# A change to a kernel

A Trainium2 kernel in raw Bass. Each change is traced through the code before it is run; then its result is given, and at the end why.

## The kernel

This version passes the check below. Parts that the changes do not touch are left out, as marked.

~~~python
import concourse.bass as bass
from concourse import mybir
from contextlib import ExitStack
N_EDGES = 206250
EDGE_TILES = 20
F32 = mybir.dt.float32
I32 = mybir.dt.int32
ALU = mybir.AluOpType
ACT = mybir.ActivationFunctionType
AX = mybir.AxisListType
def build(nc, x, src, dst, dst_row, efT, W1, b1, W2, b2, Wa1, ba1, Wa2, ba2, Wu1, bu1, Wu2, bu2, out):
    N, D = x.shape
    DE, C = efT.shape
    U = W2.shape[0]
    E = N_EDGES
    P = 128
    H2 = 2 * U
    U1 = U + 1
    TG = EDGE_TILES
    GE = TG * P
    NG = -(-C // GE)
    LAST = NG - 1
    TQ = 4
    NQ = TG // TQ
    TL = (C - LAST * GE) // P
    DUP = C - E
    WIN = P - DE
    NT = -(-N // P)
    NP = NT * P
    LT = N - (NT - 1) * P
    NBT = 4
    NB = NT // NBT
    NPAIR = (NT + 1) // 2
    UT = 8
    UB = NT // UT
    RING = 6
    ACT_ODD = 6
# ... lines 38 to 40 left out
    PIECES = [(0, 4 * NBT), (4 * NBT, 8 * NBT), (8 * NBT, NT)]
    EPS = 1e-5
    LOW = -3.0e38
    p_tab = nc.dram_tensor("p_tab", (N, H2), F32).ap()
    q_tab = nc.dram_tensor("q_tab", (N, H2), F32).ap()
    ctx = ExitStack()
    with ctx:
        def sb(name, shape, dt=F32):
            return ctx.enter_context(nc.sbuf_tensor(name, shape, dt))
        def sem(name):
            return ctx.enter_context(nc.semaphore(name))
        def flat(t):
            return t[:].rearrange("p a b -> p (a b)")
# ... lines 54 to 56 left out
        ones = sb("ones", [P, P])
# ... lines 58 to 76 left out
        base_i = sb("base_i", [1, NG], I32)
# ... lines 78 to 81 left out
        last_neg = sb("last_neg", [P, 1])
        wsum = sb("wsum", [P, 2])
        zp = sb("zp", [P, 1])
# ... lines 85 to 97 left out
        hot = sb("hot", [P, TG * WIN])
        comb = sb("comb", [P, 2, TG * P])
        s2 = sb("s2", [P, 2, TG, 2 * U1])
# ... lines 101 to 108 left out
        neg_max = sb("neg_max", [P, NG])
        fade = sb("fade", [P, 2])
        v = sb("v", [P, TG, U1])
        acc = sb("acc", [U1, NP])
        ref = sb("ref", [U1, NP])
        zall = sb("zall", [P, 1])
        rz = sb("rz", [P, 1])
        s2_all = s2[:].rearrange("p a t u -> p (a t u)")
        dst_i = s2_all[:, 0:C // P].bitcast(I32)
        rows = s2_all[:, C // P:C // P + RING * NBT * H2].rearrange("p (a t u) -> p a t u", a=RING, t=NBT)
        xc = flat(p_rows)[:, 0:2 * NPAIR * D].rearrange("p (t d) -> p t d", d=D)
        sq = flat(comb)[:, 0:NT * D].rearrange("p (t d) -> p t d", d=D)
        su = flat(p_rows)[:, 0:2 * UT * D].rearrange("p (a n) -> p a n", a=2)
        y = s2_all[:, 0:2 * UT * D].rearrange("p (a t d) -> p a t d", a=2, t=UT)
        hot_g = s2[:, 1].rearrange("p t u -> p (t u)")[:, 0:TG * P].rearrange("p (t n) -> p t n", t=TG)
        bank = [ctx.enter_context(nc.psum_tensor(f"bank{i}", [P, 512], F32)) for i in range(8)]
        ps_z = bank[0:NQ]
        ps_small = bank[5]
        ps_part = bank[6]
        ps_w = ps_small[:, 2 * P:2 * P + TG]
        iota_c = bank[7][:, 0:P]
        wa2c = bank[7][:, P:P + U]
        bu2c = bank[7][:, 2 * P:2 * P + D]
        ps_hT = bank[0:2]
        ps_p = [[bank[2], bank[3]], [bank[4], bank[6]]]
        ps_ww = bank[5]
        ps_u = [bank[3], bank[4], bank[0], bank[1], bank[2]]
        ps_zall = bank[0][:, 0:1]
        ps_y = [bank[6], bank[7]]
        (zeroed, blank, ident_ok, const_ok, w_ld, w_ld2, first_ld, x_ok, low_ok, dve_step) = (
            sem(n) for n in ("zeroed", "blank", "ident_ok", "const_ok", "w_ld", "w_ld2", "first_ld", "x_ok", "low_ok", "dve_step"))
        xc_ok, sq_ok, std_ok, ww_done, ww_ok, scale_ok = (
            sem(n) for n in ("xc_ok", "sq_ok", "std_ok", "ww_done", "ww_ok", "scale_ok"))
        x_ld = [sem(f"x_ld{h}") for h in range(len(PIECES))]
        (base_ok, baseB_done, baseB_ok, var_ok, hn_ok, hT_done, h_ok, p_done, p_act, p_dve, q_done, q_ok) = (
            sem(n) for n in ("base_ok", "baseB_done", "baseB_ok", "var_ok", "hn_ok", "hT_done", "h_ok",
                             "p_done", "p_act", "p_dve", "q_done", "q_ok"))
        row_st = [sem(f"row_st{i}") for i in range(RING)]
        ef_ld = [sem("ef_ld0"), sem("ef_ld1")]
        src_ld = [sem("src_ld0"), sem("src_ld1")]
        dst_ld, dst_b_ld = sem("dst_ld"), sem("dst_b_ld")
        win_ld = [sem("win_ld0"), sem("win_ld1")]
        gath = [[sem(f"gath{a}{q}") for q in range(NQ)] for a in range(2)]
        (row_ok, rel_ok, hot_ok, abs_ok, comb_ok) = (sem(n) for n in ("row_ok", "rel_ok", "hot_ok", "abs_ok", "comb_ok"))
        (z_done, z_ok, silu_ok, s_ok, lg_ok, qmax_ok, qmaxB_ok, top_ok, negm_ok) = (
            sem(n) for n in ("z_done", "z_ok", "silu_ok", "s_ok", "lg_ok", "qmax_ok", "qmaxB_ok", "top_ok", "negm_ok"))
        (w_ok, wm_ok, v_ok, part_done, acc_ok, ref_ok) = (
            sem(n) for n in ("w_ok", "wm_ok", "v_ok", "part_done", "acc_ok", "ref_ok"))
        (bad_ok, misfit_ok, flag_ok) = (sem(n) for n in ("bad_ok", "misfit_ok", "flag_ok"))
        (ws_ok, zp_ok, refx_ok, scaled_ok, zall_done, zall_ok, rz_ok) = (
            sem(n) for n in ("ws_ok", "zp_ok", "refx_ok", "scaled_ok", "zall_done", "zall_ok", "rz_ok"))
# ... lines 160 to 167 left out
        g_acc0, g_dve, g_silu, g_rel = sem("g_acc0"), sem("g_dve"), sem("g_silu"), sem("g_rel")
        g_zp, g_zall, g_zsum, g_rz, g_scale = (sem("g_" + n) for n in ("zp", "zall", "zsum", "rz", "scale"))
        def wait(eng, s, n):
            if not (isinstance(n, int) and n <= 0):
                eng.wait_ge(s, n)
        def groups(eng, body):
            for g in range(NG):
                body(g, g % 2)
        def tiles_of(b):
            return NBT if b < NB else 1
        def units(b):
            return UT if b < UB else 1
        def rows_of(b):
            return P if b < UB else U
        def by_act(b):
            return 2 * max(0, min(b + 1, ACT_ODD)) + max(0, b + 1 - ACT_ODD)
        def by_dve(b):
            return max(0, min(b + 1, NB) - ACT_ODD)
        def written_before(i):
            return 16 * (i // RING)
        def rows_stored(eng, fills):
            for k in range(RING):
                eng.wait_ge(row_st[k], 16 * len(range(k, fills, RING)))
        def is_last(g):
            return isinstance(g, int) and g == LAST
        def following(g):
            return tuple(g + k if not isinstance(g, int) or g + k <= LAST else None for k in (1, 2))
        def tiles(g):
            return TL if is_last(g) else TG
        def per(a, g, n):
            return (g - a) * (n // 2) + n
        def halves(t):
            return t.rearrange("p (t h u) -> p t h u", t=TQ, h=2)
        def silu_rows(a, q):
            return s2[:, a, q * TQ:(q + 1) * TQ, :].rearrange("p t (h u) -> p t h u", h=2)[:, :, :, 0:U]
        def load_window(eng, g, a):
            node = eng.value_load(base_i[0:1, bass.ds(g, 1)], min_val=0, max_val=N - WIN)
            eng.dma_start(q_win[0:WIN, a, :], q_tab[bass.ds(node, WIN), :]).then_inc(win_ld[a], 16)
        def load_ef(eng, g, a, s):
            T = tiles(g)
            eng.dma_start(comb[WIN:P, a, 0:T * P], efT[:, bass.ds(g * GE, T * P)]).then_inc(s, 16)
        def load_dst_b(eng, g):
            T = tiles(g)
            eng.dma_start(dst_b[:, 0:T * P], dst_row[:, bass.ds(g * GE, T * P)].broadcast_to([WIN, T * P])).then_inc(dst_b_ld, 16)
        x_t = x[0:(NT - 1) * P, :].rearrange("(t p) d -> p t d", p=P)
        p_t = p_tab[0:(NT - 1) * P, :].rearrange("(t p) d -> p t d", p=P)
        q_t = q_tab[0:(NT - 1) * P, :].rearrange("(t p) d -> p t d", p=P)
        out_t = out[0:(NT - 1) * P, :].rearrange("(t p) d -> p t d", p=P)
        WS = 16 * (2 * 2 + 4 + 2 + 3 + 1 + 4)
        block = ctx.enter_context(nc.Block())
        @block.sync
        def _(sp):
# ... lines 220 to 224 left out
            with nc.allow_non_contiguous_dma(reason="one dst of each group"):
                sp.dma_start(first_i[:, 0:LAST], dst_row[:, 0:LAST * GE].rearrange("a (g e) -> a g e", e=GE)[:, :, 0]).then_inc(first_ld, 16)
            sp.dma_start(first_i[:, LAST:NG], dst_row[:, LAST * GE:LAST * GE + 1]).then_inc(first_ld, 16)
            sp.dma_start(src_all[:, 0:TG], src[:, 0:TG]).then_inc(src_ld[0], 16)
            sp.dma_start(src_all[:, TG:C // P], src[:, TG:C // P]).then_inc(src_ld[1], 16)
            sp.dma_start(dst_i, dst).then_inc(dst_ld, 16)
            load_dst_b(sp, 0)
            for a in range(2):
                sp.dma_start(q_win[WIN:P, a, 0:U], W1[2 * D:2 * D + DE, :]).then_inc(w_ld2, 16)
                sp.dma_start(q_win[WIN:P, a, U:H2], Wa1[2 * D:2 * D + DE, :]).then_inc(w_ld2, 16)
            sp.dma_start(wa2[:], Wa2.rearrange("a b -> b a").broadcast_to([P, U])).then_inc(w_ld2, 16)
            sp.dma_start(ba2c[:], ba2[None, :].broadcast_to([P, 1])).then_inc(w_ld2, 16)
            sp.dma_start(w2e[0:U, :], W2).then_inc(w_ld2, 16)
            sp.dma_start(w2e[U:U1, :], b2[None, :]).then_inc(w_ld2, 16)
            for j in range(2):
                half = slice(j * D, (j + 1) * D)
                sp.dma_start(bu1c[half, :], bu1[:, None]).then_inc(w_ld2, 16)
            sp.dma_start(b_q[:, 0:U], b1[None, :].broadcast_to([P, U])).then_inc(w_ld2, 16)
            sp.dma_start(b_q[:, U:H2], ba1[None, :].broadcast_to([P, U])).then_inc(w_ld2, 16)
            sp.dma_start(bu2b[:], bu2[None, :].broadcast_to([P, D])).then_inc(w_ld2, 16)
            sp.dma_start(wu1a[:], Wu1[D:D + U, :]).then_inc(w_ld2, 16)
            sp.wait_ge(blank, 3)
# ... lines 247 to 250 left out
            def store_rows(tab, tab_t, b, i):
                if b < NB:
                    sp.dma_start(tab_t[:, b * NBT:(b + 1) * NBT, :], rows[:, i % RING, :, :]).then_inc(row_st[i % RING], 16)
                else:
                    sp.dma_start(tab[(NT - 1) * P:N, :], rows[0:LT, i % RING, 0, :]).then_inc(row_st[i % RING], 16)
# ... lines 256 to 271 left out
            def load_group(g, a):
                nxt2 = following(g)[1]
                if nxt2 is not None:
                    sp.wait_ge(abs_ok, 2 * g + 4)
                    load_dst_b(sp, nxt2)
                    sp.wait_ge(z_done, (g + 1) * NQ)
                    load_ef(sp, nxt2, a, ef_ld[a])
                    load_window(sp, nxt2, a)
# ... lines 280 to 289 left out
        def _(pool):
# ... lines 291 to 303 left out
            nc.gpsimd.affine_select(out=mask[:], in_=mask[:], compare_op=ALU.is_gt, fill=1.0,
                                    base=DUP, pattern=[[-P, TL]], channel_multiplier=-1).then_inc(const_ok, 1)
            rows_stored(pool, NB + 1)
            def gather(g, a):
                if g < 2:
                    pool.wait_ge(src_ld[g], 16)
                for q in range(tiles(g) // TQ):
                    if not (isinstance(g, int) and g < 2):
                        pool.wait_ge(z_ok, (g - 2) * NQ + q + 1)
                    for t in range(q * TQ, (q + 1) * TQ):
                        pool.indirect_dma_start(p_rows[:, a, t * H2:(t + 1) * H2], None, p_tab,
                                                bass.IndirectOffsetOnAxis(src_all[:, g * TG + t:g * TG + t + 1], 0)).then_inc(gath[a][q], 16)
            groups(pool, gather)
            pool.wait_ge(flag_ok, 1)
            misfit = pool.value_load(flag[0:1, 0:1], min_val=0, max_val=1)
            with pool.If(misfit == 1):
                nc.gpsimd.iota(tile0[:], [[P, NT]], base=0, channel_multiplier=0,
                               allow_small_or_imprecise_dtypes=True).then_inc(g_step, 1)
                def gather_all(g):
                    pool.wait_ge(g_start, g + 1)
                    pool.dma_start(dst_g[:, 0:tiles(g)], dst[:, bass.ds(g * TG, tiles(g))]).then_inc(g_ld, 16)
                    pool.dma_start(src_i[:, 0:tiles(g)], src[:, bass.ds(g * TG, tiles(g))]).then_inc(g_ld, 16)
                    load_ef(pool, g, 0, g_ld)
                    pool.wait_ge(g_ld, (g + 1) * 48)
                    pool.sem_inc(turn, 1)
                    for t in range(tiles(g)):
                        pool.indirect_dma_start(p_rows[:, 0, t * H2:(t + 1) * H2], None, p_tab,
                                                bass.IndirectOffsetOnAxis(src_i[:, t:t + 1], 0)).then_inc(g_gath, 16)
                        pool.indirect_dma_start(p_rows[:, 1, t * H2:(t + 1) * H2], None, q_tab,
                                                bass.IndirectOffsetOnAxis(dst_g[:, t:t + 1], 0)).then_inc(g_gath, 16)
                gather_all(0)
                with pool.Fori(1, LAST) as g:
# ... lines 336 to 338 left out
        def _(act):
# ... lines 340 to 349 left out
            def square(h):
                ts = slice(*PIECES[h])
                act.wait_ge(xc_ok, h + 1)
                nc.scalar.activation(sq[:, ts, :], xc[:, ts, :], ACT.Square).then_inc(sq_ok, 1)
            def root(count, t0, t1):
                act.wait_ge(var_ok, count)
                nc.scalar.activation(stat[:, 3, t0:t1], stat[:, 0, t0:t1], ACT.Sqrt).then_inc(std_ok, 1)
            def node_rows(b):
                act.wait_ge(hT_done, b + 1)
                n = (tiles_of(b) + 1) // 2 * P
                nc.scalar.activation(hP[:, 2 * b * P:2 * b * P + n], ps_hT[b % 2][:, 0:n], ACT.Relu).then_inc(h_ok, 1)
            def take_p(b):
                act.wait_ge(p_done, b + 1)
                wait(act, row_st[b % RING], written_before(b))
                for j in range(min(2 if b < ACT_ODD else 1, tiles_of(b))):
                    n = (tiles_of(b) + 1) // 2
                    nc.scalar.activation(rows[:, b % RING, j:tiles_of(b):2, :], ps_p[b % 2][j][:, 0:n * H2].rearrange("p (k u) -> p k u", u=H2),
                                         ACT.Copy).then_inc(p_act, 1)
# ... lines 368 to 379 left out
            HALF = [(0, 2 * TQ * P), (2 * TQ * P, TG * P)]
            def one_hot_abs(g, a, k):
                c0, c1 = HALF[k][0], min(HALF[k][1], tiles(g) * P)
                if k == 0:
                    act.wait_ge(dst_b_ld, 16 * (g + 1))
                    wait(act, z_done, (g - 1) * NQ)
                nc.scalar.activation(comb[0:WIN, a, c0:c1], dst_b[:, c0:c1], ACT.Abs, bias=row_of[0:WIN, bass.ds(g, 1)]).then_inc(abs_ok, 1)
            def one_hot_relu(g, a, k):
                c0, c1 = HALF[k][0], min(HALF[k][1], tiles(g) * P)
                act.wait_ge(abs_ok, 2 * g + k + 1)
                nc.scalar.activation(comb[0:WIN, a, c0:c1], comb[0:WIN, a, c0:c1], ACT.Relu, scale=-1.0, bias=ones[0:WIN, 0:1]).then_inc(comb_ok, 1)
            act.wait_ge(row_ok, 1)
            for g in range(2):
                for k in range(2):
                    one_hot_abs(g, g, k)
                    one_hot_relu(g, g, k)
            nc.scalar.activation(ref[:], ones[0:U1, 0:1].broadcast_to([U1, NP]), ACT.Copy, scale=LOW).then_inc(low_ok, 1)
            def weights(g, a):
                act.wait_ge(negm_ok, 4 * (g + 1))
                nm = neg_max[:, bass.ds(g, 1)]
                act.sem_inc(turn, 1)
                nc.scalar.activation(ps_w[:, 0:tiles(g)], lgb[:, 0:tiles(g)], ACT.Exp, bias=nm).then_inc(w_ok, 1)
                if not (isinstance(g, int) and g == 0):
                    nc.scalar.activation(fade[:, a:a + 1], neg_max[:, bass.ds(g - 1, 1)], ACT.Exp, scale=-1.0, bias=nm).then_inc(w_ok, 1)
                else:
                    nc.scalar.activation(fade[:, a:a + 1], row_no[:], ACT.Exp).then_inc(w_ok, 1)
            def group(g, a):
                nxt2 = following(g)[1]
                if is_last(g):
                    weights(g - 1, 1 - a)
                for q in range(tiles(g) // TQ):
                    act.wait_ge(z_ok, g * NQ + q + 1)
                    nc.scalar.activation(silu_rows(a, q), halves(ps_z[q][:]), ACT.Silu).then_inc(silu_ok, 1)
                    if q == 2:
                        if g > 0 and not is_last(g):
                            weights(g - 1, 1 - a)
                        if nxt2 is not None:
                            one_hot_abs(nxt2, a, 0)
                    if q == 3 and nxt2 is not None:
                        one_hot_relu(nxt2, a, 0)
                    if q == 4 and nxt2 is not None:
                        one_hot_abs(nxt2, a, 1)
                        one_hot_relu(nxt2, a, 1)
            groups(act, group)
            weights(LAST, 0)
            act.wait_ge(ref_ok, 2 * LAST + 1)
            act.wait_ge(low_ok, 3)
            for b in range(UB + 1):
                c = slice(b * UT * P, (b * UT + units(b)) * P)
                nc.scalar.activation(ref[:, c], ref[:, c], ACT.Exp, bias=last_neg[0:U1, :]).then_inc(refx_ok, 1)
            act.wait_ge(flag_ok, 1)
            misfit = act.value_load(flag[0:1, 0:1], min_val=0, max_val=1)
            with act.If(misfit == 1):
                def group_any(g):
                    for q in range(tiles(g) // TQ):
                        act.wait_ge(g_zok, g * NQ + q + 1)
                        nc.scalar.activation(silu_rows(0, q), halves(ps_z[q % 2][:]), ACT.Silu).then_inc(g_th, 1)
                    act.wait_ge(g_negm, g + 1)
                    nc.scalar.activation(ps_w[:, 0:tiles(g)], lgb[:, 0:tiles(g)], ACT.Exp, bias=neg_max[:, 1:2]).then_inc(g_w, 1)
                    nc.scalar.activation(fade[:, 0:1], neg_max[:, 0:1], ACT.Exp, scale=-1.0, bias=neg_max[:, 1:2]).then_inc(g_w, 1)
                group_any(0)
                with act.Fori(1, LAST) as g:
                    group_any(g)
# ... lines 443 to 449 left out
        def _(pe):
            pe.wait_ge(ident_ok, 1)
            pe.wait_ge(w_ld, 128)
            def transpose_rows(b):
                pe.wait_ge(hn_ok, min(b // NBT, 2) + 1)
                wait(pe, h_ok, b - 1)
                for k in range((tiles_of(b) + 1) // 2):
                    pair = xc[:, 4 * b + 2 * k:4 * b + 2 * k + 2, :].rearrange("p t d -> p (t d)")
                    last = nc.tensor.transpose(ps_hT[b % 2][:, k * P:(k + 1) * P], pair, ident[:])
                last.then_inc(hT_done, 1)
            def table_rows(b, w, done):
                for t in range(tiles_of(b)):
                    k, half = t // 2, slice(t % 2 * D, (t % 2 + 1) * D)
                    last = nc.tensor.matmul(ps_p[b % 2][t % 2][:, k * H2:(k + 1) * H2], hP[half, (2 * b + k) * P:(2 * b + k + 1) * P], w[half, :],
                                            start=True, stop=True)
                last.then_inc(done, 1)
            transpose_rows(0)
            for b in range(NB + 1):
# ... lines 468 to 473 left out
                if b == 9:
                    pe.wait_ge(base_ok, 1)
                    nc.tensor.matmul(ps_small[:, 0:NG], ones[0:1, :], base_f[:], start=True, stop=True).then_inc(baseB_done, 1)
            for b in range(NB + 1):
                if b == 0:
# ... lines 479 to 483 left out
            pe.wait_ge(baseB_ok, 1)
            nc.tensor.transpose(ps_ww[0:U, 0:U1], w2e[:], ident[0:U1, 0:U1]).then_inc(ww_done, 1)
            pe.wait_ge(ww_ok, 1)
            nc.tensor.matmul(ps_ww[0:U1, 0:U], w2T[:], wu1a[:], start=True, stop=True).then_inc(ww_done, 1)
            pe.wait_ge(ww_ok, 2)
            pe.wait_ge(q_ok, NB + 1)
            def zmm(g, a, q):
                if q == 0:
                    pe.wait_ge(ef_ld[a], per(a, g, 16))
                    pe.wait_ge(win_ld[a], per(a, g, 16))
                wait(pe, silu_ok, (g - 1) * NQ + q + 1)
                if q in (0, 2):
                    pe.wait_ge(comb_ok, 2 * g + 1 + q // 2)
                for t in range(q * TQ, (q + 1) * TQ):
                    last = nc.tensor.matmul(ps_z[q][:, (t % TQ) * H2:(t % TQ + 1) * H2], comb[:, a, t * P:(t + 1) * P], q_win[:, a, :],
                                            start=True, stop=True)
                last.then_inc(z_done, 1)
            def sums(g):
                pe.wait_ge(v_ok, g + 1)
                pe.wait_ge(hot_ok, 2 * g + 2)
                wait(pe, acc_ok, g)
                T = tiles(g)
                if g == 1:
                    pe.wait_ge(bad_ok, 1)
                    nc.tensor.transpose(ps_part[0:1, P:2 * P], bad[:, 2:3], ident[:])
                for t in range(T):
                    last = nc.tensor.matmul(ps_part[0:U1, 0:WIN], v[:, t, :], hot[:, t * WIN:(t + 1) * WIN], start=(t == 0), stop=(t == T - 1))
                last.then_inc(part_done, 1)
            def group(g, a):
                nxt = following(g)[0]
                late = not (isinstance(g, int) and g == 0)
                quarters = range(tiles(nxt) // TQ) if nxt is not None else []
                for q in [q for q in (0,) if q in quarters]:
                    zmm(nxt, 1 - a, q)
                for q in [q for q in (1, 2) if q in quarters]:
                    zmm(nxt, 1 - a, q)
                if late:
                    sums(g - 1)
                for q in [q for q in (3, 4) if q in quarters]:
                    zmm(nxt, 1 - a, q)
            def own_part(b):
                n = (units(b) + 1) // 2 * P
                wait(pe, su_ok, b - 4)
                nc.tensor.matmul(ps_u[b % 5][0:rows_of(b), 0:n], wu1d[:, 0:rows_of(b)], hP[:, b * UT // 2 * P:b * UT // 2 * P + n], start=True, stop=False)
            for q in range(NQ):
                zmm(0, 0, q)
            groups(pe, group)
            pe.wait_ge(silu_ok, (LAST - 1) * NQ + 5)
            own_part(0)
            own_part(1)
            pe.wait_ge(zp_ok, 1)
            pe.wait_ge(silu_ok, LAST * NQ + TL // TQ)
            nc.tensor.matmul(ps_zall, ones[:], zp[:], start=True, stop=True).then_inc(zall_done, 1)
            sums(LAST)
            pe.wait_ge(flag_ok, 1)
            misfit = pe.value_load(flag[0:1, 0:1], min_val=0, max_val=1)
            with pe.If(misfit == 1):
                def group_any(g):
                    pe.wait_ge(g_ld, (g + 1) * 48)
                    T = tiles(g)
                    for q in range(T // TQ):
                        wait(pe, g_zok, g * NQ + q - 1)
                        pe.sem_inc(turn, 1)
                        for t in range(q * TQ, (q + 1) * TQ):
                            last = nc.tensor.matmul(ps_z[q % 2][:, (t % TQ) * H2:(t % TQ + 1) * H2], comb[WIN:P, 0, t * P:(t + 1) * P], q_win[WIN:P, 0, :],
                                                    start=True, stop=True)
                        last.then_inc(g_z, 1)
                    pe.wait_ge(g_pmax, g + 1)
                    nc.tensor.transpose(ps_small[0:1, 0:P], pmax[:], ident[:]).then_inc(g_maxT, 1)
                    pe.wait_ge(g_gmax, g + 1)
                    nc.tensor.matmul(ps_small[:, 0:1], ones[0:1, :], gmax[:], start=True, stop=True).then_inc(g_maxB, 1)
                    pe.wait_ge(g_v, g + 1)
                    def tile_sums(i):
                        pe.wait_ge(g_hot, i + 1)
                        for t in range(T):
                            last = nc.tensor.matmul(ps_part[0:U1, 0:P], v[:, t, :], hot_g[:, t, :], start=(t == 0), stop=(t == T - 1))
                        last.then_inc(g_part, 1)
                    pe.sem_inc(turn, 1)
                    with pe.Fori(0, NT) as i:
                        tile_sums(g * NT + i)
                group_any(0)
                with pe.Fori(1, LAST) as g:
                    group_any(g)
                group_any(LAST)
                pe.wait_ge(g_zp, 1)
                nc.tensor.matmul(ps_zall, ones[:], zp[:], start=True, stop=True).then_inc(g_zall, 1)
                pe.wait_ge(g_scale, 1)
            pe.wait_ge(scale_ok, 1)
            def aggregate(b):
                n = (units(b) + 1) // 2
                pe.wait_ge(scaled_ok, b + 1)
                for j in range(min(2, units(b))):
                    cols = acc[:, b * UT * P:(b * UT + units(b)) * P].rearrange("p (t n) -> p t n", n=P)[:, j::2, :]
                    last = nc.tensor.matmul(ps_u[b % 5][j * U:(j + 1) * U, 0:n * P].rearrange("p (t n) -> p t n", n=P), wws[:], cols,
                                            start=False, stop=True)
                last.then_inc(u_done, 1)
            def new_rows(b):
                pe.wait_ge(su_ok, b + 1)
                wait(pe, y_ok, b - 1)
                for k in range((units(b) + 1) // 2):
                    n = D * min(2, units(b) - 2 * k)
                    last = nc.tensor.matmul(ps_y[b % 2][:, k * P:k * P + n], su[0:n, b % 2, k * P:(k + 1) * P], wu2d[0:n, 0:n], start=True, stop=True)
                last.then_inc(y_done, 1)
            own_part(2)
            for b in range(UB + 1):
                aggregate(b)
                if 3 + b <= UB:
                    own_part(3 + b)
                if b > 0:
                    new_rows(b - 1)
            new_rows(UB)
        @block.vector
        def _(dve):
            steps = [0]
            def chain(ins):
                steps[0] += 1
                ins.then_inc(dve_step, 1)
                dve.wait_ge(dve_step, steps[0])
            var, std, inv, t1, t2, scale = (stat[:, i, :] for i in (0, 3, 4, 1, 2, 5))
            def centre(h):
                ts, big = slice(*PIECES[h]), [P, PIECES[h][1] - PIECES[h][0], D]
                dve.wait_ge(x_ld[h], 32 if h == 2 else 16)
                chain(nc.vector.tensor_reduce(stat[:, 0, ts], x_sb[:, ts, :], AX.X, ALU.add))
                chain(nc.vector.tensor_scalar(stat[:, 1, ts], stat[:, 0, ts], 1.0 / D, None, ALU.mult))
                nc.vector.tensor_tensor(xc[:, ts, :], x_sb[:, ts, :], stat[:, 1, ts].unsqueeze(2).broadcast_to(big), ALU.subtract).then_inc(xc_ok, 1)
            def variance(h):
                ts = slice(*PIECES[h])
                dve.wait_ge(sq_ok, h + 1)
                chain(nc.vector.tensor_reduce(stat[:, 2, ts], sq[:, ts, :], AX.X, ALU.add))
                nc.vector.tensor_scalar(var[:, ts], stat[:, 2, ts], 1.0 / D, EPS, ALU.mult, ALU.add).then_inc(var_ok, 1)
            def inverse_root(count, a, b):
                ts = slice(a, b)
                dve.wait_ge(std_ok, count)
                chain(nc.vector.reciprocal(inv[:, ts], std[:, ts]))
                chain(nc.vector.tensor_tensor(t1[:, ts], var[:, ts], inv[:, ts], ALU.mult))
                chain(nc.vector.tensor_tensor(t2[:, ts], t1[:, ts], inv[:, ts], ALU.mult))
                chain(nc.vector.tensor_scalar(t1[:, ts], t2[:, ts], -0.5, 1.5, ALU.mult, ALU.add))
                chain(nc.vector.tensor_tensor(scale[:, ts], inv[:, ts], t1[:, ts], ALU.mult))
            def normalise(h):
                ts, big = slice(*PIECES[h]), [P, PIECES[h][1] - PIECES[h][0], D]
                nc.vector.tensor_tensor(xc[:, ts, :], xc[:, ts, :], scale[:, ts].unsqueeze(2).broadcast_to(big), ALU.mult).then_inc(hn_ok, 1)
            def take_p(b):
                dve.wait_ge(p_done, b + 1)
                wait(dve, row_st[b % RING], written_before(b))
                nc.vector.tensor_copy(rows[:, b % RING, 1::2, :], ps_p[b % 2][1][:, 0:2 * H2].rearrange("p (k u) -> p k u", u=H2)).then_inc(p_dve, 1)
            def take_q(b):
                i = NB + 1 + b
                dve.wait_ge(q_done, b + 1)
                wait(dve, row_st[i % RING], written_before(i))
                for j in range(min(2, tiles_of(b))):
                    n = (tiles_of(b) + 1) // 2
                    last = nc.vector.tensor_tensor(rows[:, i % RING, j:tiles_of(b):2, :], ps_p[b % 2][j][:, 0:n * H2].rearrange("p (k u) -> p k u", u=H2),
                                                   b_q[:].unsqueeze(1).broadcast_to([P, n, H2]), ALU.add)
                last.then_inc(q_ok, 1)
            centre(0)
            centre(1)
# ... lines 640 to 650 left out
            chain(nc.vector.tensor_scalar(base_f[:], first_f[:], float(N - WIN), None, ALU.min))
            nc.vector.tensor_copy(base_i[:], base_f[:]).then_inc(base_ok, 1)
            for b in range(ACT_ODD, NB):
                take_p(b)
            dve.wait_ge(baseB_done, 1)
            dve.wait_ge(const_ok, 4)
            nc.vector.tensor_scalar(row_of[:], ps_small[:, 0:NG], -1.0, row_no[:], ALU.mult, ALU.add).then_inc(row_ok, 1)
            nc.vector.tensor_copy(base[:], ps_small[:, 0:NG]).then_inc(baseB_ok, 1)
            dve.wait_ge(w_ld2, WS)
            for b in range(NB + 1):
# ... lines 661 to 663 left out
            CG = LAST * TG
            nc.vector.tensor_tensor(rel[:, 0:CG].rearrange("p (g t) -> p g t", t=TG), dst_i[:, 0:CG].rearrange("p (g t) -> p g t", t=TG),
                                    base[:, 0:LAST].unsqueeze(2).broadcast_to([P, LAST, TG]), ALU.subtract).then_inc(rel_ok, 1)
            nc.vector.tensor_scalar(rel[:, CG:CG + TL], dst_i[:, CG:CG + TL], base[:, LAST:NG], None, ALU.subtract).then_inc(rel_ok, 1)
            dve.wait_ge(ww_done, 1)
            nc.vector.tensor_copy(w2T[:], ps_ww[0:U, 0:U1]).then_inc(ww_ok, 1)
            chain(nc.vector.tensor_copy(wa2c, wa2[:]))
            chain(nc.vector.tensor_copy(bu2c, bu2b[:]))
            chain(nc.vector.tensor_copy(iota_c, iota[:]))
            dve.wait_ge(ww_done, 2)
            nc.vector.tensor_copy(ww[:], ps_ww[0:U1, 0:U]).then_inc(ww_ok, 1)
            nc.vector.memset(zp[:], 0.0)
            rows_stored(dve, 2 * (NB + 1))
            chain(nc.vector.memset(s2[:, :, :, U:U1], 1.0))
            def worst_fit():
                dve.wait_ge(rel_ok, 2)
                chain(nc.vector.tensor_tensor(back[:, 0:LAST], base_f[:, 0:LAST], base_f[:, 1:NG], ALU.subtract))
                chain(nc.vector.tensor_reduce(bad1[:, 0:1], back[:, 0:LAST], AX.X, ALU.max))
                chain(nc.vector.tensor_reduce(bad[:, 0:1], rel[:], AX.X, ALU.max))
                chain(nc.vector.tensor_reduce(bad[:, 1:2], rel[:], AX.X, ALU.min))
                chain(nc.vector.tensor_scalar(bad[:, 0:1], bad[:, 0:1], float(1 - WIN), None, ALU.add))
                nc.vector.scalar_tensor_tensor(bad[:, 2:3], bad[:, 1:2], -1.0, bad[:, 0:1], ALU.mult, ALU.max).then_inc(bad_ok, 1)
            def set_flag():
                dve.wait_ge(misfit_ok, 1)
                chain(nc.vector.tensor_tensor(bad1[:, 2:3], bad1[:, 1:2], bad1[:, 0:1], ALU.max))
                nc.vector.tensor_scalar(flag[:], bad1[:, 2:3], 0.0, None, ALU.is_gt).then_inc(flag_ok, 1)
            def one_hots(g, k):
                T = tiles(g)
                t0, n = k * (T // 2), T // 2
                nc.vector.tensor_tensor(hot[:, t0 * WIN:(t0 + n) * WIN].rearrange("p (t n) -> p t n", t=n),
                                        iota_c[:, 0:WIN].unsqueeze(1).broadcast_to([P, n, WIN]),
                                        rel[:, bass.ds(g * TG + t0, n)].unsqueeze(2).broadcast_to([P, n, WIN]), ALU.is_equal).then_inc(hot_ok, 1)
            def set_ref(g, node):
                nc.vector.tensor_scalar(ref[:, bass.ds(node, WIN)], ones[0:U1, 0:WIN], neg_max[0:U1, bass.ds(g, 1)], -1.0, ALU.mult, ALU.mult).then_inc(ref_ok, 1)
            def add_part(g, a):
                node = dve.value_load(base_i[0:1, bass.ds(g, 1)], min_val=0, max_val=N - WIN)
                dve.wait_ge(part_done, g + 1)
                if g == 1:
                    nc.vector.tensor_reduce(bad1[:, 1:2], ps_part[0:1, P:2 * P], AX.X, ALU.max).then_inc(misfit_ok, 1)
                    set_flag()
                win = acc[:, bass.ds(node, WIN)]
                nc.vector.scalar_tensor_tensor(win, win, fade[0:U1, a:a + 1], ps_part[0:U1, 0:WIN], ALU.mult, ALU.add).then_inc(acc_ok, 1)
                set_ref(g, node)
                nc.vector.scalar_tensor_tensor(zp[:], zp[:], fade[:, a:a + 1], wsum[:, a:a + 1], ALU.mult, ALU.add).then_inc(ref_ok, 1)
            def logits(a, q0, q1, silu_sem, silu_count, s_sem, base_count):
                t0, t1 = q0 * TQ, q1 * TQ
                att = s2[:, a, t0:t1, U1:U1 + U]
                dve.wait_ge(silu_sem, silu_count)
                wait(dve, s_sem, base_count)
                nc.vector.tensor_tensor(prod[:, 0:t1 - t0], att, wa2c.unsqueeze(1).broadcast_to([P, t1 - t0, U]), ALU.mult).then_inc(s_sem, 1)
                dve.wait_ge(s_sem, base_count + 1)
                nc.vector.tensor_reduce(lg[:, t0:t1], prod[:, 0:t1 - t0], AX.X, ALU.add).then_inc(s_sem, 1)
            def weigh(T, a, ab):
                nc.vector.tensor_reduce(wsum[:, a:a + 1], ps_w[:, 0:T], AX.X, ALU.add)
                return nc.vector.tensor_tensor(v[:, 0:T, :], s2[:, ab, 0:T, 0:U1], ps_w[:, 0:T].unsqueeze(2).broadcast_to([P, T, U1]), ALU.mult)
            def add_rows(g, a, q):
                dve.wait_ge(z_done, g * NQ + q + 1)
                dve.wait_ge(gath[a][q], per(a, g, 16 * TQ))
                nc.vector.tensor_tensor(ps_z[q][:], ps_z[q][:], p_rows[:, a, q * 512:(q + 1) * 512], ALU.add).then_inc(z_ok, 1)
            def biased(g):
                T = tiles(g)
                dve.wait_ge(s_ok, (g + 1) * 4 if g < LAST else g * 4 + T // TQ * 2)
                nc.vector.tensor_scalar(lgb[:, 0:T], lg[:, 0:T], ba2c[:], None, ALU.add).then_inc(lg_ok, 1)
                for k in range(1, 4):
                    lanes = slice(32 * k, 32 * (k + 1))
                    nc.vector.tensor_scalar(lgb[0:32, k * T:(k + 1) * T], lg[lanes, 0:T], ba2c[lanes, :], None, ALU.add).then_inc(lg_ok, 1)
            def lane_max(g):
                T = tiles(g)
                dve.wait_ge(lg_ok, 4 * (g + 1))
                nc.vector.tensor_reduce(qmax[:], lgb[0:32, 0:4 * T], AX.X, ALU.max).then_inc(qmax_ok, 1)
            def spread_max(g):
                dve.wait_ge(qmax_ok, g + 1)
                nc.vector.transpose(qmaxB[:], qmax[:].broadcast_to([32, 32])).then_inc(qmaxB_ok, 1)
                dve.wait_ge(qmaxB_ok, g + 1)
                nc.vector.tensor_reduce(top[:], qmaxB[:], AX.X, ALU.max).then_inc(top_ok, 1)
            def running_max(g):
                dve.wait_ge(top_ok, g + 1)
                wait(dve, negm_ok, 4 * g)
                for k in range(4):
                    nm = neg_max[32 * k:32 * (k + 1), bass.ds(g, 1)]
                    if g == 0:
                        nc.vector.tensor_scalar(nm, top[:], -1.0, None, ALU.mult).then_inc(negm_ok, 1)
                    else:
                        nc.vector.scalar_tensor_tensor(nm, top[:], -1.0, neg_max[0:32, bass.ds(g - 1, 1)], ALU.mult, ALU.min).then_inc(negm_ok, 1)
            def weighted(g, a):
                T = tiles(g)
                dve.wait_ge(w_ok, 2 * g + 2)
                weigh(T, a, a).then_inc(v_ok, 1)
            def group(g, a):
                nxt = g + 1
# ... lines 754 to 758 left out
                logits(a, 0, 2, silu_ok, g * NQ + 2, s_ok, g * 4)
                if late:
                    running_max(g - 1)
                if g > 1:
                    add_part(g - 2, a)
                if late:
                    one_hots(g - 1, 0)
                add_rows(g, a, 3)
                if late:
                    one_hots(g - 1, 1)
                    weighted(g - 1, 1 - a)
                add_rows(g, a, 4)
                logits(a, 2, NQ, silu_ok, g * NQ + NQ, s_ok, g * 4 + 2)
                biased(g)
                add_rows(nxt, 1 - a, 0)
                lane_max(g)
            def last_group(g, a):
                Q = TL // TQ
                spread_max(g - 1)
                running_max(g - 1)
                add_part(g - 2, a)
                one_hots(g - 1, 0)
                one_hots(g - 1, 1)
                weighted(g - 1, 1 - a)
                for q in range(Q):
                    if q > 0:
                        add_rows(g, a, q)
                    logits(a, q, q + 1, silu_ok, g * NQ + q + 1, s_ok, g * 4 + q * 2)
                    if q == Q - 2:
                        add_part(g - 1, 1 - a)
                        one_hots(g, 0)
                        one_hots(g, 1)
                biased(g)
                lane_max(g)
            def total_weight(zall_done, zall_ok, rz_ok, scale_ok):
                dve.wait_ge(zall_done, 1)
                nc.vector.tensor_copy(zall[:], ps_zall).then_inc(zall_ok, 1)
                dve.wait_ge(zall_ok, 1)
                nc.vector.reciprocal(rz[:], zall[:]).then_inc(rz_ok, 1)
                dve.wait_ge(rz_ok, 1)
                nc.vector.tensor_scalar(wws[:], ww[:], rz[0:U1, :], None, ALU.mult).then_inc(scale_ok, 1)
            add_rows(0, 0, 0)
            for g in range(LAST):
                group(g, g % 2)
                if g == 0:
                    worst_fit()
                if g == 2:
                    nc.vector.tensor_tensor(x_sb[:], x_sb[:], bu2c.unsqueeze(1).broadcast_to([P, NT, D]), ALU.add).then_inc(x_ok, 1)
            last_group(LAST, 0)
            node = dve.value_load(base_i[0:1, LAST:NG], min_val=0, max_val=N - WIN)
            spread_max(LAST)
            running_max(LAST)
            dve.wait_ge(negm_ok, 4 * NG)
            set_ref(LAST, node)
            nc.vector.tensor_copy(last_neg[:], neg_max[:, LAST:NG]).then_inc(low_ok, 1)
            dve.wait_ge(w_ok, 2 * NG)
            nc.vector.tensor_tensor(ps_w[:, 0:TL], ps_w[:, 0:TL], mask[:], ALU.mult).then_inc(wm_ok, 1)
            dve.wait_ge(wm_ok, 1)
            nc.vector.tensor_reduce(wsum[:, 0:1], ps_w[:, 0:TL], AX.X, ALU.add).then_inc(ws_ok, 1)
            dve.wait_ge(ws_ok, 1)
            nc.vector.scalar_tensor_tensor(zp[:], zp[:], fade[:, 0:1], wsum[:, 0:1], ALU.mult, ALU.add).then_inc(zp_ok, 1)
            nc.vector.tensor_tensor(v[:, 0:TL, :], s2[:, 0, 0:TL, 0:U1], ps_w[:, 0:TL].unsqueeze(2).broadcast_to([P, TL, U1]), ALU.mult).then_inc(v_ok, 1)
            total_weight(zall_done, zall_ok, rz_ok, scale_ok)
            dve.wait_ge(part_done, NG)
            win = acc[:, bass.ds(node, WIN)]
            nc.vector.scalar_tensor_tensor(win, win, fade[0:U1, 0:1], ps_part[0:U1, 0:WIN], ALU.mult, ALU.add).then_inc(acc_ok, 1)
            dve.wait_ge(acc_ok, NG)
            misfit = dve.value_load(flag[0:1, 0:1], min_val=0, max_val=1)
            with dve.If(misfit == 1):
                nc.vector.memset(acc[:], 0.0).then_inc(g_acc0, 1)
                nc.vector.memset(neg_max[:, 0:1], -LOW).then_inc(g_acc0, 1)
                nc.vector.memset(zp[:], 0.0).then_inc(g_acc0, 1)
                dve.wait_ge(g_acc0, 3)
                dve.wait_ge(g_step, 1)
                def group_any(g):
                    nc.vector.memset(bad[:, 0:1], 0.0).then_inc(g_start, 1)
                    k = [0]
                    per_group = NQ + 6
                    T = tiles(g)
                    def link(ins):
                        k[0] += 1
                        ins.then_inc(g_dve, 1)
                        dve.wait_ge(g_dve, g * per_group + k[0])
                    dve.wait_ge(g_gath, g * 32 * TG + 32 * T)
                    for q in range(T // TQ):
                        dve.wait_ge(g_z, g * NQ + q + 1)
                        link(nc.vector.tensor_tensor(ps_z[q % 2][:], ps_z[q % 2][:], p_rows[:, 0, q * 512:(q + 1) * 512], ALU.add))
                        nc.vector.tensor_tensor(ps_z[q % 2][:], ps_z[q % 2][:], p_rows[:, 1, q * 512:(q + 1) * 512], ALU.add).then_inc(g_zok, 1)
                        logits(0, q, q + 1, g_th, g * NQ + q + 1, g_silu, (g * NQ + q) * 2)
                    dve.wait_ge(g_silu, (g * NQ + T // TQ) * 2)
                    link(nc.vector.tensor_scalar(lgb[:, 0:T], lg[:, 0:T], ba2c[:], None, ALU.add))
                    nc.vector.tensor_reduce(pmax[:], lgb[:, 0:T], AX.X, ALU.max).then_inc(g_pmax, 1)
                    dve.wait_ge(g_maxT, g + 1)
                    nc.vector.tensor_reduce(gmax[:], ps_small[0:1, 0:P], AX.X, ALU.max).then_inc(g_gmax, 1)
                    dve.wait_ge(g_maxB, g + 1)
                    nc.vector.scalar_tensor_tensor(neg_max[:, 1:2], ps_small[:, 0:1], -1.0, neg_max[:, 0:1], ALU.mult, ALU.min).then_inc(g_negm, 1)
                    dve.wait_ge(g_w, 2 * g + 2)
                    link(nc.vector.tensor_copy(neg_max[:, 0:1], neg_max[:, 1:2]))
                    if is_last(g):
                        link(nc.vector.tensor_tensor(ps_w[:, 0:T], ps_w[:, 0:T], mask[:], ALU.mult))
                    weigh(T, 0, 0).then_inc(g_v, 1)
                    dve.wait_ge(g_v, g + 1)
                    link(nc.vector.scalar_tensor_tensor(zp[:], zp[:], fade[:, 0:1], wsum[:, 0:1], ALU.mult, ALU.add))
                    link(nc.vector.tensor_scalar(acc[:], acc[:], fade[0:U1, 0:1], None, ALU.mult))
                    link(nc.vector.tensor_copy(rel_g[:, 0, 0:T], dst_g[:, 0:T]))
                    if not is_last(g):
                        link(nc.vector.memset(bad[:, 1:2], 0.0))
                        assert k[0] == per_group
                    def tile_sums(i, count):
                        nc.vector.tensor_scalar(rel_g[:, 1, 0:T], rel_g[:, 0, 0:T], tile0[:, bass.ds(i, 1)], None, ALU.subtract).then_inc(g_rel, 1)
                        dve.wait_ge(g_rel, count + 1)
                        nc.vector.tensor_tensor(hot_g[:, 0:T, :], iota_c.unsqueeze(1).broadcast_to([P, T, P]),
                                                rel_g[:, 1, 0:T].unsqueeze(2).broadcast_to([P, T, P]), ALU.is_equal).then_inc(g_hot, 1)
                        dve.wait_ge(g_part, count + 1)
                        cols = acc[:, bass.ds(i * P, P)]
                        nc.vector.tensor_tensor(cols, cols, ps_part[0:U1, 0:P], ALU.add).then_inc(g_acc, 1)
                        dve.wait_ge(g_acc, count + 1)
                    dve.sem_inc(turn, 1)
                    with dve.Fori(0, NT) as i:
                        tile_sums(i, g * NT + i)
                group_any(0)
                with dve.Fori(1, LAST) as g:
                    group_any(g)
                group_any(LAST)
                dve.sem_inc(g_zp, 1)
                total_weight(g_zall, g_zsum, g_rz, g_scale)
                dve.wait_ge(refx_ok, UB + 1)
                nc.vector.memset(ref[:], 1.0).then_inc(g_acc0, 1)
                dve.wait_ge(g_acc0, 4)
            def rescale(b):
                c = slice(b * UT * P, (b * UT + units(b)) * P)
                dve.wait_ge(refx_ok, b + 1)
                nc.vector.tensor_tensor(acc[:, c], acc[:, c], ref[:, c], ALU.mult).then_inc(scaled_ok, 1)
            def whole_y(b):
                n = units(b)
                dve.wait_ge(y_done, b + 1)
                wait(dve, out_st[b % 2], 8 * (b - b % 2))
                nc.vector.tensor_tensor(y[:, b % 2, 0:n, :], ps_y[b % 2][:, 0:n * D].rearrange("p (t d) -> p t d", t=n),
                                        x_sb[:, b * UT:b * UT + n, :], ALU.add).then_inc(y_ok, 1)
            dve.wait_ge(x_ok, 1)
            rescale(0)
            rescale(1)
            for b in range(UB + 1):
                if b + 2 <= UB:
                    rescale(b + 2)
                whole_y(b)
_INS = ["x"] + ["L0_gnn_" + n for n in ("W1", "b1", "W2", "b2", "Wa1", "ba1", "Wa2", "ba2", "Wu1", "bu1", "Wu2", "bu2")]
def kernel(**inputs):
# ... lines 907 to 909 left out
    P = 128
    GE = EDGE_TILES * P
    full = N_EDGES // GE * GE
    last = -(-(N_EDGES - full) // (4 * P)) * 4 * P
# ... lines 914 to 925 left out
    for name in ["x", "src", "dst", "dst_row", "efT"] + _INS[1:]:
        a = np.ascontiguousarray(laid[name])
        arrays[name] = a
        args.append(nc.dram_tensor(name, a.shape, mybir.dt.from_np(a.dtype), kind="ExternalInput").ap())
    args.append(nc.dram_tensor("out", inputs["x"].shape, F32, kind="ExternalOutput").ap())
# ... lines 931 to 934 left out
~~~

## The check

Each version is built for the chip and then run in the instruction-level simulator with its race detector on. The run must end, and the outputs must be finite and agree with the reference within bounds. A version can fail by a data race, a semaphore race, a deadlock, NaN or inf, wrong values, a read of memory that it has not written, or a refusal by the build. The simulator fills memory that was never written with NaN and refuses most reads of bytes that still belong to an earlier tile.

## Change 1, to the kernel above

~~~diff
--- before.py
+++ after.py
@@ -133,7 +133,7 @@
         ps_p = [[bank[2], bank[3]], [bank[4], bank[6]]]
         ps_ww = bank[5]
         ps_u = [bank[3], bank[4], bank[0], bank[1], bank[2]]
-        ps_zall = bank[0][:, 0:1]
+        ps_zall = bank[7][:, 2 * P + D:2 * P + D + 1]
         ps_y = [bank[6], bank[7]]
         (zeroed, blank, ident_ok, const_ok, w_ld, w_ld2, first_ld, x_ok, low_ok, dve_step) = (
             sem(n) for n in ("zeroed", "blank", "ident_ok", "const_ok", "w_ld", "w_ld2", "first_ld", "x_ok", "low_ok", "dve_step"))
@@ -421,6 +421,7 @@
                         one_hot_abs(nxt2, a, 1)
                         one_hot_relu(nxt2, a, 1)
             groups(act, group)
+            nc.scalar.activation(rz[:], ones[:, 0:1], ACT.Exp)
             weights(LAST, 0)
             act.wait_ge(ref_ok, 2 * LAST + 1)
             act.wait_ge(low_ok, 3)
@@ -531,10 +532,19 @@
             pe.wait_ge(silu_ok, (LAST - 1) * NQ + 5)
             own_part(0)
             own_part(1)
-            pe.wait_ge(zp_ok, 1)
             pe.wait_ge(silu_ok, LAST * NQ + TL // TQ)
-            nc.tensor.matmul(ps_zall, ones[:], zp[:], start=True, stop=True).then_inc(zall_done, 1)
-            sums(LAST)
+            for b in range(2, 5):
+                own_part(b)
+            pe.wait_ge(acc_ok, LAST)
+            pe.wait_ge(v_ok, NG)
+            for t in range(TL):
+                if t in (0, TL // 2):
+                    pe.wait_ge(hot_ok, 2 * LAST + 1 + 2 * t // TL)
+                if t == TL // 2 + 2:
+                    pe.wait_ge(zp_ok, 1)
+                    nc.tensor.matmul(ps_zall, ones[:], zp[:], start=True, stop=True).then_inc(zall_done, 1)
+                last = nc.tensor.matmul(ps_part[0:U1, 0:WIN], v[:, t, :], hot[:, t * WIN:(t + 1) * WIN], start=(t == 0), stop=(t == TL - 1))
+            last.then_inc(part_done, 1)
             pe.wait_ge(flag_ok, 1)
             misfit = pe.value_load(flag[0:1, 0:1], min_val=0, max_val=1)
             with pe.If(misfit == 1):
@@ -567,6 +577,8 @@
                 group_any(LAST)
                 pe.wait_ge(g_zp, 1)
                 nc.tensor.matmul(ps_zall, ones[:], zp[:], start=True, stop=True).then_inc(g_zall, 1)
+                own_part(2)
+                own_part(3)
                 pe.wait_ge(g_scale, 1)
             pe.wait_ge(scale_ok, 1)
             def aggregate(b):
@@ -584,11 +596,10 @@
                     n = D * min(2, units(b) - 2 * k)
                     last = nc.tensor.matmul(ps_y[b % 2][:, k * P:k * P + n], su[0:n, b % 2, k * P:(k + 1) * P], wu2d[0:n, 0:n], start=True, stop=True)
                 last.then_inc(y_done, 1)
-            own_part(2)
             for b in range(UB + 1):
                 aggregate(b)
-                if 3 + b <= UB:
-                    own_part(3 + b)
+                if b < 2:
+                    own_part(5 + b)
                 if b > 0:
                     new_rows(b - 1)
             new_rows(UB)
@@ -774,6 +785,7 @@
                 lane_max(g)
             def last_group(g, a):
                 Q = TL // TQ
+                node = dve.value_load(base_i[0:1, LAST:NG], min_val=0, max_val=N - WIN)
                 spread_max(g - 1)
                 running_max(g - 1)
                 add_part(g - 2, a)
@@ -784,12 +796,9 @@
                     if q > 0:
                         add_rows(g, a, q)
                     logits(a, q, q + 1, silu_ok, g * NQ + q + 1, s_ok, g * 4 + q * 2)
-                    if q == Q - 2:
-                        add_part(g - 1, 1 - a)
-                        one_hots(g, 0)
-                        one_hots(g, 1)
                 biased(g)
                 lane_max(g)
+                return node
             def total_weight(zall_done, zall_ok, rz_ok, scale_ok):
                 dve.wait_ge(zall_done, 1)
                 nc.vector.tensor_copy(zall[:], ps_zall).then_inc(zall_ok, 1)
@@ -804,25 +813,23 @@
                     worst_fit()
                 if g == 2:
                     nc.vector.tensor_tensor(x_sb[:], x_sb[:], bu2c.unsqueeze(1).broadcast_to([P, NT, D]), ALU.add).then_inc(x_ok, 1)
-            last_group(LAST, 0)
-            node = dve.value_load(base_i[0:1, LAST:NG], min_val=0, max_val=N - WIN)
+            node = last_group(LAST, 0)
             spread_max(LAST)
             running_max(LAST)
             dve.wait_ge(negm_ok, 4 * NG)
+            nc.vector.tensor_copy(last_neg[:], neg_max[:, LAST:NG]).then_inc(low_ok, 1)
+            add_part(LAST - 1, 1)
             set_ref(LAST, node)
-            nc.vector.tensor_copy(last_neg[:], neg_max[:, LAST:NG]).then_inc(low_ok, 1)
+            one_hots(LAST, 0)
             dve.wait_ge(w_ok, 2 * NG)
             nc.vector.tensor_tensor(ps_w[:, 0:TL], ps_w[:, 0:TL], mask[:], ALU.mult).then_inc(wm_ok, 1)
             dve.wait_ge(wm_ok, 1)
+            nc.vector.tensor_tensor(v[:, 0:TL, :], s2[:, 0, 0:TL, 0:U1], ps_w[:, 0:TL].unsqueeze(2).broadcast_to([P, TL, U1]), ALU.mult).then_inc(v_ok, 1)
+            one_hots(LAST, 1)
             nc.vector.tensor_reduce(wsum[:, 0:1], ps_w[:, 0:TL], AX.X, ALU.add).then_inc(ws_ok, 1)
             dve.wait_ge(ws_ok, 1)
             nc.vector.scalar_tensor_tensor(zp[:], zp[:], fade[:, 0:1], wsum[:, 0:1], ALU.mult, ALU.add).then_inc(zp_ok, 1)
-            nc.vector.tensor_tensor(v[:, 0:TL, :], s2[:, 0, 0:TL, 0:U1], ps_w[:, 0:TL].unsqueeze(2).broadcast_to([P, TL, U1]), ALU.mult).then_inc(v_ok, 1)
             total_weight(zall_done, zall_ok, rz_ok, scale_ok)
-            dve.wait_ge(part_done, NG)
-            win = acc[:, bass.ds(node, WIN)]
-            nc.vector.scalar_tensor_tensor(win, win, fade[0:U1, 0:1], ps_part[0:U1, 0:WIN], ALU.mult, ALU.add).then_inc(acc_ok, 1)
-            dve.wait_ge(acc_ok, NG)
             misfit = dve.value_load(flag[0:1, 0:1], min_val=0, max_val=1)
             with dve.If(misfit == 1):
                 nc.vector.memset(acc[:], 0.0).then_inc(g_acc0, 1)
@@ -884,7 +891,13 @@
                 total_weight(g_zall, g_zsum, g_rz, g_scale)
                 dve.wait_ge(refx_ok, UB + 1)
                 nc.vector.memset(ref[:], 1.0).then_inc(g_acc0, 1)
-                dve.wait_ge(g_acc0, 4)
+                nc.vector.memset(fade[:, 0:1], 1.0).then_inc(g_acc0, 1)
+                nc.vector.memset(ps_part[0:U1, 0:WIN], 0.0).then_inc(g_acc0, 1)
+                dve.wait_ge(g_acc0, 6)
+            dve.wait_ge(part_done, NG)
+            win = acc[:, bass.ds(node, WIN)]
+            nc.vector.scalar_tensor_tensor(win, win, fade[0:U1, 0:1], ps_part[0:U1, 0:WIN], ALU.mult, ALU.add).then_inc(acc_ok, 1)
+            dve.wait_ge(acc_ok, NG)
             def rescale(b):
                 c = slice(b * UT * P, (b * UT + units(b)) * P)
                 dve.wait_ge(refx_ok, b + 1)
~~~

### Trace

1. Inventory, in diff order.
- `ps_zall` moves from bank 0 column 0 to bank 7 column `2 * P + D`.
- ACT gains an unsignalled Exp into `rz` before `weights(LAST, 0)`.
- PE: `own_part(2..4)` (banks 0, 1, 2) go before the last sums. `sums(LAST)` is opened up with split `hot_ok` waits, and the zall matmul sits at t = TL//2+2.
- PE misfit branch repeats `own_part(2)` and `own_part(3)`. The tail issues `own_part(5 + b)` for b < 2.
- DVE: `node` is loaded at the start of `last_group`. `add_part(LAST-1)` and both last `one_hots` move after `running_max(LAST)`, and `last_neg`, `v` and `wsum` are reordered.
- DVE: the last `acc` update moves below the misfit If, which gains two memsets and a wait for 6.

2. Constants. 206250 edges give 80 full groups of 2560 and a rest of 1450, padded to 1536. So C = 206336, NG = 81, LAST = 80, TL = 12, and TL//TQ = 3. A z bank holds TQ*H2 = 512 columns, so H2 = 128 and U = 64; paired transposes give D = 64. The new tail covers own_part 0..6, so it needs UB = 6. N is not printed, and `NT % 8 == 1` holds by the code's own tail. With NT = 49 all seven parts are issued exactly once. The old order issues 0, 1, 2, then 3..6, which is the same set.

3. Is the new `ps_zall` column free? Bank 7 holds `iota_c` at 0..127, `wa2c` at 128..191 and `bu2c` at 256..319. Column 320 is new and inside 512. The matmul's `start=True` clears written-bits of the bank but not data, as the Trainium skill's PSUM page states, and the constants there are only read by DVE. Data stays.

4. Can PE write bank 7 while DVE reads it? The PSUM page makes same bank and quadrant a collision even at other columns. The last DVE readers are `logits` (`wa2c`) and `one_hots(LAST, 1)` (`iota_c`). PE waits `zp_ok` 1, incremented by an instruction that DVE issues after both and after `dve.wait_ge(ws_ok, 1)`. PE has also waited `hot_ok` 162 at t = 6. Next, DVE reads the bank only after `zall_done`. `bu2c` was used at g == 2. `ps_y[1]` is written after `scale_ok`, hence after the copy of `ps_zall`. No collision is left there.

5. Split `hot_ok` waits. Each of groups 0..79 adds 2, so 160. At t = 0 the target is 160+1+0 = 161; at t = 6, `2 * t // TL` is 12//12 = 1, so 162. `one_hots(LAST, k)` covers tiles 0..5 and 6..11, so each wait covers its tiles. `v_ok`: 80 from `weighted` plus one equals NG. `acc_ok` 80 comes from `add_part(79)`.

6. Does the split accumulation break? The zall matmul between t = 7 and t = 8 starts in bank 7, while ps_part is bank 6. Its clear covers only its own bank, so the ps_part group keeps its bits.

7. Early `own_part(2..4)` in banks 0..2. Before them PE waits `silu_ok` 403 = 80*5+3, so all three last quarters have been added by DVE and read by ACT. `own_part(0)`, `own_part(1)` use banks 3, 4 after 79*5+5 = 400, as before. On the normal path no other matmul starts in banks 0..2 before `aggregate`, now that `ps_zall` has left bank 0.

8. Tail. b = 0: `aggregate(0)`, then `own_part(5)` waits `su_ok` 1 and writes bank 3. b = 1: `aggregate(1)`, `own_part(6)` waits `su_ok` 2 and writes bank 4, then `new_rows(0)`. Is this a cycle? `su_ok` 2 needs `u_done` 2, already issued; `su` has two halves, so its second fill should need no `y_done`. The ACT lines for that are not printed. DVE's `rescale(0)` and `rescale(1)` precede the first `whole_y`, so aggregate(1) needs no y. b = 2: aggregate(2) needs `rescale(2)`, issued before `whole_y(0)`. Nothing circular appears.

9. Waiting order among DVE, PE and ACT at the end. DVE: `running_max(80)`, `last_neg`, `add_part(79)` waiting `part_done` 80. That comes from PE `sums(79)`, which needs `v_ok` 80, `hot_ok` 160 and `acc_ok` 79; all are given in `last_group` (`add_part(78)` gives 79). ACT needs `negm_ok` 324 for `weights(80)`, supplied earlier. DVE then waits `w_ok` 162, writes `v`, `hot` and `zp`; PE answers with `zall_done` and `part_done` 81. It progresses.

10. Does delaying `add_part(79)` leave its inputs intact? It reads `fade[:, 1]` and `wsum[:, 1]`; `weights(80)` writes `fade[:, 0]`, and the new reduce writes `wsum[:, 0]`. `fade[:, 0]`'s older reader `add_part(78)` is before `negm_ok` 324 on DVE. `ps_part` still holds group 79, because PE waits `acc_ok` 80 before t = 0. `hot` and `v` are rewritten only after `part_done` 80. The ACT write of `ps_w` is bank 5 while DVE reads bank 6.

11. `ref`. `set_ref(79)` is now followed by the zp update and `set_ref(80)` on overlapping windows, with no wait between. Could the writes swap? Both are DVE writes, which the PSUM page says is a strict FIFO queue, and the vector page describes a flush before the next op starts. The documented same-engine hazard is a stale read, and neither `set_ref` reads `ref`. The order keeps group 80's value on top. `ref_ok` reaches 161 with `set_ref(80)`, the value ACT waits for, and `last_neg` is covered by `low_ok` 3.

12. `rz` is written by ACT then DVE. The Exp precedes `weights(80)` on ACT's FIFO queue, and DVE waits `w_ok` 162 before the reciprocal. ACT reads only `ones`. Nobody uses the Exp value; it appears to pull the table load forward.

13. Same-engine reads. Masking waits `wm_ok` before `v` and the reduce read `ps_w`. `zp` from `add_part(79)` is read after `ws_ok`, incremented by a later DVE instruction. The last `acc` update follows `part_done` 81, which PE reaches only after `acc_ok` 80. `rescale` follows `acc_ok` 81.

14. Final update after the If, normal path: `fade[:, 0]` and `ps_part` are unchanged since `weights(80)` and the last sums. `node` is loaded from `base_i[LAST]` and lives across other loads and the If. Each `value_load` yields its own value, used likewise within `add_part`; register pressure cannot be totalled, though one longer-lived value is small.

15. Misfit path. Groups overwrite banks 0, 1, so `own_part(2)` and `own_part(3)` are redone after the zall matmul; bank 2 keeps `own_part(4)`. With `fade` = 1 and `ps_part` = 0 the final update adds nothing. `g_acc0` totals 3+1+1+1 = 6. DVE's memset of bank 6 follows the last `g_part` wait, and PE touches bank 6 next in `new_rows(0)`, after `scaled_ok`.

16. Weighing. The riskiest new access is the zall matmul into bank 7 beside `iota_c`, closed by `pe.wait_ge(zp_ok, 1)` behind `one_hots(LAST, 1)`. What remains is the unwaited `ref` write pair and the register lifetime, neither showing a fault. The forecast is a pass.

Verdict before the run: it passes the check (chance of passing: 82 in 100).

### Result

The version failed with a data race.

~~~text
RaceCondition: Single-core race (core 0)
WRITE(ref) without proper synchronization with prior op WRITE(ref) which is DVE instruction #2263, but this WRITE is only synchronized with DVE instructions through #2260.
Prior Instruction I-19395 : DVE TensorScalarPtr out=[dt.float32@ref_set:R[DVE_tmp_19393][[6272, 65], [1, 96]]] in=[dt.float32@ones_set:[[128, 65], [1, 96]], dt.float32@neg_max_set+79:[[81, 65], [1, 1]], -1] op0=AluOpType.mult reverse0=False op1=AluOpType.mult reverse1=False apply_transpose=False is_tensor_scalar_addr=False is_scalar_tensor_tensor=False is_tensor_tensor_scan=False negate_second_output=False  update:S[ref_ok]++1
Current Instruction I-19401 : DVE TensorScalarPtr out=[dt.float32@ref_set:R[DVE_tmp_19399][[6272, 65], [1, 96]]] in=[dt.float32@ones_set:[[128, 65], [1, 96]], dt.float32@neg_max_set+80:[[81, 65], [1, 1]], -1] op0=AluOpType.mult reverse0=False op1=AluOpType.mult reverse1=False apply_transpose=False is_tensor_scalar_addr=False is_scalar_tensor_tensor=False is_tensor_tensor_scan=False negate_second_output=False  update:S[ref_ok]++1
~~~

## Trying a fix

The message names two DVE writes of 96 columns of `ref`: #2263 reads `neg_max_set+79`, the `set_ref` inside `add_part(LAST - 1, 1)`; the current one reads `neg_max_set+80`, `set_ref(LAST, node)`. The current write is ordered only through #2260. That fits `dve.wait_ge(negm_ok, 4 * NG)` covering the last `running_max` write, with `last_neg` as #2261 and the `acc` update as #2262. Change 1 moved `add_part` below that wait, so no completion wait separates the two register-addressed windows. Step 11 lists the pair but relies on queue order. A repair must order the second write after the first. Eighty `add_part` calls give `ref_ok` two each, 160 = 2 * LAST, so a wait for that before `set_ref(LAST, node)` covers the write and keeps the new order. The moved `zp` and `acc` updates already have later waits.

~~~diff
--- before.py
+++ after.py
@@ -820,4 +820,5 @@
             nc.vector.tensor_copy(last_neg[:], neg_max[:, LAST:NG]).then_inc(low_ok, 1)
             add_part(LAST - 1, 1)
+            dve.wait_ge(ref_ok, 2 * LAST)
             set_ref(LAST, node)
             one_hots(LAST, 0)
~~~

The 160 increments all come from DVE instructions issued before the wait, so it cannot deadlock, and it orders the group 79 `ref` write and `zp` update before what follows. ACT still waits for 161, which `set_ref(LAST, node)` supplies. The risk is a fault hidden behind this one, in the final `acc` update below the If or the early `own_part` calls; their waits and counts hold when recounted. Chance of passing: 88 in 100.

The patched version passed the check.

The run confirms that `dve.wait_ge(ref_ok, 2 * LAST)` orders the two `ref` writes for the checker; the patched version was not run on a chip. It cures the fault and keeps every move of change 1. It gives up issuing `set_ref(LAST, node)` straight behind the `zp` update. The target 160 waits for that update as well; By the count, 159, which `set_ref(79)` itself brings, would be enough for `ref`; that version was not run.

## Why change 1 failed

The rule that decides the case comes from the message: issue order alone does not order two DVE writes to the same bytes. Before the change, `add_part(g - 1, 1 - a)` ran inside `last_group`, so `dve.wait_ge(negm_ok, 4 * NG)` stood between the two `set_ref` writes.

Harm on a chip is unclear and not run. The Trainium skill's VectorE page says the DRAIN is no data-visibility fence, but what it measures there is stale reads, which one intervening op removed.

The trace in hindsight. Step 11 found the exact pair, then closed it with "Both are DVE writes, which the PSUM page says is a strict FIFO queue". That took queue order as proof that the first write is complete when the second issues. The VectorE page it also leaned on warns that the flush is "not a data-visibility fence". That "neither `set_ref` reads `ref`" leaves the write-write pair open.

The printed code showed the gap. `add_part` ends in two `ref_ok` increments, and the next DVE line is `set_ref(LAST, node)` without a `ref_ok` or other wait. Step 1 noted the reordering, but no step listed which waits the moved call lost. `chain` and the many self-waits also show that in many places the kernel puts a wait between dependent DVE instructions and does not trust program order alone.

Step 16 repeated the error: it listed "the unwaited `ref` write pair" as showing no fault. The counts in steps 5 and 11 hold; with the wait added, the patched version passed.

To carry over. When a call is moved past a wait on the same engine, list the writes that wait used to cover and check each against the next read or write of the same bytes. For this checker, DVE issue order does not order two overlapping writes; a wait or an explicit drain must.
